# A tower of mixer, ternary layer, sparse attention and int8 feed-forward

A Trainium2 kernel in raw Bass, and a series of changes to it. Each change is traced through the code, then its result is given.

The kernel sends eight samples of 256 tokens through a mixer, a ternary layer, a 16-head attention whose weights are `Relu` of score minus threshold, and an int8 gated feed-forward. In attention the tensor engine forms queries, keys, scores, transposed weights, values and projection in PSUM banks, the scalar engine copies most of them to SBUF and forms the weights, the vector engine finds the thresholds and adds the residual, and the Pool engine supplies reciprocal square roots. The loop is pipelined: while the scores of sample i are made, the weights of sample j = i - 1 are applied. Semaphores that count per sample or per head order the engines, and a chain semaphore orders the vector engine's own steps. SBUF buffers of different phases share one arena, `room`, and `attention(B)` repeats the attention with full rows if a sum of weights exceeds its tolerance.

## The inputs

The reference program's inputs, by name, type and shape:

~~~text
x: int32 [8, 256]
L0_tok_symbol_table: float32 [250, 256]
L0_tok_level_emb: float32 [4, 256]
L0_tok_prec_emb: float32 [7, 256]
L0_tok_scale_weights: float32 [5]
L0_tok_freq_adjust: float32 [128]
L0_tok_comb_weights: float32 [5]
L0_attn_w: float32 [256]
L0_attn_u: float32 [256]
L0_attn_mix_k: float32 [256]
L0_attn_mix_v: float32 [256]
L0_attn_mix_r: float32 [256]
L0_attn_Wk: float32 [256, 256]
L0_attn_Wv: float32 [256, 256]
L0_attn_Wr: float32 [256, 256]
L0_attn_Wo: float32 [256, 256]
L0_ffn_w1: float32 [1024, 256]
L0_ffn_conv_w: float32 [1024, 1, 3]
L0_ffn_conv_b: float32 [1024]
L0_ffn_w2: float32 [256, 1024]
L1_attn_w_attn: float32 [256, 768]
L1_attn_b_attn: float32 [768]
L1_attn_w_proj: float32 [256, 256]
L1_attn_b_proj: float32 [256]
L1_ffn_clip_x: float32 [1]
L1_ffn_clip_down: float32 [1]
L1_ffn_w_gate: float32 [704, 256]
L1_ffn_w_up: float32 [704, 256]
L1_ffn_w_down: float32 [256, 704]
~~~

## The kernel

This version passes the check below. Parts that the changes do not touch are left out, as marked.

~~~python
from contextlib import ExitStack
import numpy as np
import concourse.bass as bass
from concourse import mybir
F32, BF16, I32 = mybir.dt.float32, mybir.dt.bfloat16, mybir.dt.int32
ALU, ACT, AX = mybir.AluOpType, mybir.ActivationFunctionType, mybir.AxisListType
P = 128
B, S, D = 8, 256, 256
TT = S // P
DC = D // P
V = 250
HID, HC = 1024, 8
H, HD = 16, 16
SLOT = 32
QC = H * SLOT // P
FF, FC = 704, 6
CH = 4
NCAND = 8 * CH
ROWS = H * TT
FULL_NEWTON = 20
GROUPS = ((0, 10), (10, 16))
SUM_TOL = 2.0 ** -15
NEWTON = 4
MAGIC = 12582912.0
NEG = -1e30
EPS = 1e-5
ATTN_SCALE = 0.25
TWO_PI_HI, TWO_PI_MID, TWO_PI_LO = 6.28125, 0.0019350051879882812, 3.0199157663e-07
class Chain:
    def __init__(self, eng, sem):
        self.eng, self.sem, self.base, self.n, self.total = eng, sem, 0, 0, 0
    def enter(self, i, per, times):
        self.total += self.n
        self.base = self.total + i * per
        self.n, self.per, self.times = 0, per, times
    def leave(self):
        assert self.n == self.per, (self.n, self.per)
        self.total += self.per * self.times
        self.base, self.n = self.total, 0
    def inc(self, ins):
        ins.then_inc(self.sem, 1)
        self.n += 1
    def sync(self):
        self.eng.wait_ge(self.sem, self.base + self.n)
    def step(self, ins):
        self.inc(ins)
        self.sync()
    def sync_apart(self, scratch):
        self.sync()
        self.inc(self.eng.memset(scratch, 0.0))
DEBUG = None
def tower(nc, d, out):
    ctx = ExitStack()
    with ctx:
        def sb(name, shape, dt=F32):
            return ctx.enter_context(nc.sbuf_tensor(name, shape, dt))
        def sem(name):
            return ctx.enter_context(nc.semaphore(name))
        bank = [ctx.enter_context(nc.psum_tensor(f"bank{i}", [P, 512], F32)) for i in range(8)]
        class Arena:
            def __init__(self, tensor):
                self.tensor, self.at = tensor, 0
            def take(self, shape, dt=F32):
                n = int(np.prod(shape))
                words = n if dt == F32 else n // 2
                ap = self.tensor[:, self.at:self.at + words]
                self.at += words
                assert self.at <= self.tensor.shape[1], self.at
                if dt != F32:
                    ap = ap.bitcast(dt)
                if len(shape) > 1:
                    names = " ".join(f"d{i}" for i in range(len(shape)))
                    ap = ap.rearrange(f"p ({names}) -> p {names}", **{f"d{i}": n for i, n in enumerate(shape)})
                return ap
            def back(self, at=0):
                self.at = at
        ident = sb("ident", [P, P])
# ... lines 78 to 131 left out
        ternary = sb("ternary", [P, HID * D // P])
        early = Arena(ternary[:])
        w1q = early.take([DC, HID], BF16)
        w2q = early.take([HC, D], BF16)
        wguf = [w[:, 0:FC * D].rearrange("p (n d) -> p n d", n=FC)
                for w in (wkvr[:].rearrange("p j c d -> p (j c d)"), ternary[:])]
        conv = sb("conv", [P, HC, 4])
# ... lines 139 to 153 left out
        cmax = room.take([S])
        room.back()
        wqk = sb("wqk", [P, 2, DC, H * SLOT])
        wv = sb("wv", [P, DC, D])
        bqk = sb("bqk", [P, 2, QC])
        v_bias = sb("v_bias", [P, D])
        wproj = sb("wproj", [P, QC, D])
        b_proj = sb("b_proj", [P, D])
        inv_k = sb("inv_k", [P, 2, 8])
        xTg = room.take([DC, S])
        qT = room.take([QC, S])
        kT_s = room.take([QC, S])
        vA = room.take([TT, H * SLOT])
        z = room.take([H, 3 * P])
        thresholds_at = room.at
        cand = room.take([ROWS, NCAND])
        cdiff = room.take([2, ROWS, NCAND])
        csum = room.take([ROWS, 8])
        creset = room.take([ROWS, 8])
        crow = room.take([ROWS, 8])
        tau = room.take([ROWS])
        tstep = room.take([4, ROWS])
        ntau = room.take([ROWS])
        weights = room.take([4, 3 * P])
        PT = room.take([4, 3 * P])
        yT = room.take([QC, S])
        flag = sb("flag", [1, 1], I32)
        sums = sb("sums", [P, B])
        amax4 = sb("amax4", [P, B + 4])
        room.back()
        gus = sb("gus", [P, 2, FC])
        guinv = sb("guinv", [P, 2, FC])
        room.back(thresholds_at)
        guq = room.take([2, FC, D], BF16)
        gusx = sb("gusx", [P, 2, FC])
        ds = sb("ds", [P, 2, DC])
        wguT = sb("wguT", [P, DC, 2 * FC * P], BF16)
        wdT = sb("wdT", [P, FC, D], BF16)
        wdq = room.take([DC, FC * P], BF16)
        ds_row = sb("ds_row", [P, D])
        clips = sb("clips", [P, 2])
        glob = sb("glob", [P, 8])
        room.back()
        gated = room.take([FC, B * S])
        TB = 512
        xq4T = room.take([DC, TB], BF16)
        sg = room.take([2, TB])
        gq = room.take([FC, TB], BF16)
        outb = room.take([2, 4, D])
        xr = outb[:, 0]
        NTB = B * S // TB
# ... lines 205 to 250 left out
        f_cmaxT = sem("f_cmaxT")
        f_s2 = sem("f_s2")
        f_s2r = sem("f_s2r")
        f_hq = sem("f_hq")
        f_o = sem("f_o")
        f_h = sem("f_h")
        g_var = sem("g_var")
        g_rstd = sem("g_rstd")
        g_xn = sem("g_xn")
        g_xT = sem("g_xT")
        g_xTs = sem("g_xTs")
        g_q = sem("g_q")
        g_k = sem("g_k")
        g_v = sem("g_v")
        g_qs = sem("g_qs")
        g_ks = sem("g_ks")
        g_vs = sem("g_vs")
        g_s = sem("g_s")
        g_z = sem("g_z")
        g_tau = sem("g_tau")
        g_p = sem("g_p")
        g_pT = sem("g_pT")
        g_pTs = sem("g_pTs")
        g_y = sem("g_y")
        g_ys = sem("g_ys")
        g_o = sem("g_o")
        g_h = sem("g_h")
        g_flag = sem("g_flag")
        newton_chain = sem("newton_chain")
# ... lines 280 to 299 left out
        LD_TOK, LD_W, LD_LATE = 16 * 13, 16 * 15, 16 * 2
# ... lines 301 to 333 left out
        def _(pool):
            pool.memset(neg_half[:], -0.5).then_inc(ones_set, 1)
            pool.wait_ge(ones_set, 1)
            def mixer_rsqrt(b):
                pool.wait_ge(a_var, b + 1)
                pool.tensor_tensor(rstd[:], veps[:], neg_half[:], ALU.pow).then_inc(a_rstd, 1)
            def ternary_rsqrt(b):
                pool.wait_ge(f_var, b + 1)
                pool.tensor_tensor(rstd_f[:], veps_f[:], neg_half[:], ALU.pow).then_inc(f_rstd, 1)
# ... lines 343 to 346 left out
            ternary_rsqrt(B - 1)
            def attention(first):
                def rsqrt(n):
                    pool.wait_ge(g_var, n)
                    pool.tensor_tensor(rstd[:], veps[:], neg_half[:], ALU.pow).then_inc(g_rstd, 1)
                with pool.Fori(0, 2 * B) as n:
                    rsqrt(n + (2 * first + 1))
# ... lines 354 to 359 left out
        def _(act):
# ... lines 361 to 367 left out
            def mixer_transposed(b):
                act.wait_ge(a_xT, b + 1)
                act.activation(xT[:, :, 1:S + 1], bank[0][:].rearrange("p (c s) -> p c s", c=DC),
                               ACT.Copy).then_inc(a_xTs, 1)
            def mixer_exponentials(b):
                for j, e in enumerate((e1, e2, e3, e4)):
                    act.wait_ge(a_t[j], b + 1)
                    act.activation(e[:], e[:], ACT.Exp).then_inc(a_e[j], 1)
                act.wait_ge(a_r, b + 1)
                act.activation(er[:], bank[3][:].rearrange("p (c s) -> p c s", c=DC), ACT.Exp,
                               scale=-1.0).then_inc(a_e[4], 1)
            def ternary_transposed(b):
                act.wait_ge(f_xqT, b + 1)
                act.activation(xqT[:], bank[7][:, 0:S].bitcast(BF16).rearrange("p (c s) -> p c s", c=DC),
                               ACT.Copy).then_inc(f_xqTs, 1)
                act.activation(dq_row[:], bank[7][:, S:2 * S], ACT.Copy).then_inc(f_dqr, 1)
            def middle_tap(b):
                act.wait_ge(f_deq, b + 1)
                for m in range(HC):
                    tap = act.activation(cv[:, m, :], hidT[:, m, 1:S + 1], ACT.Identity,
                                         bias=conv[:, m, 3:4], scale=conv[:, m, 1:2])
                tap.then_inc(f_tap, 1)
            def silu(b):
                act.wait_ge(f_conv, b + 1)
                act.activation(cv[:], cv[:], ACT.Silu).then_inc(f_silu, 1)
# ... lines 393 to 403 left out
            def queries_keys(i):
                act.wait_ge(g_xT, i + 1)
                act.activation(xTg[:], bank[2][:].rearrange("p (c s) -> p c s", c=DC), ACT.Copy)\
                   .then_inc(g_xTs, 1)
                for first, ready, dst, scale, done in ((0, g_q, qT, ATTN_SCALE, g_qs), (2, g_k, kT_s, 1.0, g_ks)):
                    act.wait_ge(ready, i + 1)
                    for m in range(QC):
                        ins = act.activation(dst[:, m, :], bank[first + m // 2][:, (m % 2) * S:(m % 2 + 1) * S],
                                             ACT.Identity, bias=bqk[:, first // 2, m:m + 1], scale=scale)
                    ins.then_inc(done, 1)
            def scores(i, n):
                act.wait_ge(g_s, i * H + (n + 1))
                act.activation(z[:, n, :], bank[2 + n % 2][:, 0:3 * P], ACT.Copy).then_inc(g_z, 1)
            def weigh(i, n):
                act.wait_ge(g_tau, i * len(GROUPS) + (1 if n < GROUPS[0][1] else 2))
                if n >= 4:
                    act.wait_ge(g_pT, i * H + (n - 3))
                for t, lo, hi in ((0, 0, P), (1, P, 3 * P)):
                    ins = act.activation(weights[:, n % 4, lo:hi], z[:, n, lo:hi], ACT.Relu,
                                         bias=ntau[:, 2 * n + t:2 * n + t + 1])
                ins.then_inc(g_p, 1)
            def transposed(i, n):
                act.wait_ge(g_pT, i * H + (n + 1))
                act.activation(PT[:, n % 4, :], bank[n % 2][:, 0:3 * P], ACT.Copy).then_inc(g_pTs, 1)
            def outputs(i, m):
                act.wait_ge(g_y, i * QC + (m + 1))
                act.activation(yT[:, m, :], bank[5 + m % 2][:, 0:S], ACT.Copy).then_inc(g_ys, 1)
            def heads(i, j):
                if j is not None:
                    weigh(j, 0)
                    weigh(j, 1)
                for n in range(H):
                    if j is not None:
                        if n + 2 < H:
                            weigh(j, n + 2)
                        transposed(j, n)
                        if n % 4 == 2 and n > 4:
                            outputs(j, n // 4 - 1)
                    if i is not None:
                        scores(i, n)
                if j is not None:
                    outputs(j, QC - 1)
            def attention(first):
                queries_keys(first)
                heads(first, None)
                with act.Fori(0, B - 1) as b:
                    queries_keys(b + (first + 1))
                    heads(b + (first + 1), b + first)
                heads(None, first + B - 1)
            attention(0)
            act.wait_ge(g_flag, 1)
# ... lines 455 to 458 left out
            with act.Fori(0, NTB) as tb:
                act.wait_ge(i_xT, tb + 1)
                for m in range(DC):
                    ins = act.activation(xq4T[:, m, :], bank[m][:], ACT.Identity, bias=iota[:, 3:4])
                ins.then_inc(i_xTs, 1)
                for m in range(FC):
                    act.wait_ge(i_g, tb * FC + (m + 1))
                    if m >= 2:
                        act.wait_ge(i_gu, tb * FC + (m - 1))
                    act.activation(sg[:, m % 2, :], bank[2 + m % 2][:], ACT.Silu, scale=gusx[:, 0, m:m + 1])\
                       .then_inc(i_sg, 1)
        @block.tensor
        def _(pe_):
# ... lines 472 to 492 left out
            def mixer_transposes(b):
                pe_.wait_ge(a_xn, b + 1)
                for t in range(TT):
                    for c in range(DC):
                        mm = pe_.transpose(bank[0][:, c * S + t * P:c * S + (t + 1) * P],
                                           xn[:, t, c * P:(c + 1) * P], ident[:])
                mm.then_inc(a_xT, 1)
# ... lines 500 to 508 left out
            def mixer_output(b):
                pe_.wait_ge(a_rw, b + 1)
                for t in range(TT):
                    for c in range(DC):
                        mm = pe_.matmul(bank[0][:, t * D:(t + 1) * D], rw[:, c, t * P:(t + 1) * P],
                                        wkvr[:, 3, c, :], start=(c == 0), stop=(c == DC - 1))
                mm.then_inc(a_o, 1)
# ... lines 516 to 536 left out
            def token_maxima(b):
                pe_.wait_ge(f_cmax, b + 1)
                for t in range(TT):
                    mm = pe_.transpose(bank[4][:, t * P:(t + 1) * P], cmax[:, t * P:(t + 1) * P], ident[:])
                mm.then_inc(f_cmaxT, 1)
            def token_scales(b):
                pe_.wait_ge(f_s2, b + 1)
                for t in range(TT):
                    mm = pe_.transpose(bank[5][:, t * P:(t + 1) * P],
                                       qscale[:, t:t + 1].broadcast_to([P, P]), ident[:])
                mm.then_inc(f_s2r, 1)
            def ternary_output(b):
                pe_.wait_ge(f_hq, b + 1)
                for t in range(TT):
                    for m in range(HC):
                        mm = pe_.matmul(bank[6][:, t * D:(t + 1) * D], hq[:, m, t * P:(t + 1) * P],
                                        w2q[:, m, :], start=(m == 0), stop=(m == HC - 1))
                mm.then_inc(f_o, 1)
# ... lines 555 to 558 left out
            pe_.wait_ge(f_sum, 1)
            pe_.matmul(bank[7][:, 0:2], ones[:], wsum[:, 0:2], start=True, stop=True).then_inc(f_mean, 1)
            pe_.wait_ge(f_w, 1)
            with pe_.Fori(0, B - 1) as b:
# ... lines 563 to 573 left out
            token_maxima(B - 1)
            token_scales(B - 1)
            ternary_output(B - 1)
            def queries_keys(i, behind):
                pe_.wait_ge(g_xn, i + 1)
                if behind:
                    pe_.wait_ge(g_z, i * H)
                for t in range(TT):
                    for c in range(DC):
                        mm = pe_.transpose(bank[2][:, c * S + t * P:c * S + (t + 1) * P],
                                           xn[:, t, c * P:(c + 1) * P], ident[:])
                mm.then_inc(g_xT, 1)
                pe_.wait_ge(g_xTs, i + 1)
                for j, done in ((0, g_q), (1, g_k)):
                    for m in range(QC):
                        for c in range(DC):
                            mm = pe_.matmul(bank[2 * j + m // 2][:, (m % 2) * S:(m % 2 + 1) * S],
                                            wqk[:, j, c, m * P:(m + 1) * P], xTg[:, c, :],
                                            start=(c == 0), stop=(c == DC - 1))
                    mm.then_inc(done, 1)
            def scores(i, n):
                if n == 0:
                    pe_.wait_ge(g_ks, i + 1)
                if n >= 2:
                    pe_.wait_ge(g_z, i * H + (n - 1))
                r, m, o = slice(SLOT * (n % 4), SLOT * (n % 4) + HD), n // 4, bank[2 + n % 2]
                pe_.matmul(o[:, 0:P], qT[r, m, 0:P], kT_s[r, m, 0:P], start=True, stop=False,
                           skip_group_check=True)
                pe_.matmul(o[:, P:3 * P], qT[r, m, P:2 * P], kT_s[r, m, :], start=False, stop=False,
                           skip_group_check=True)
                pe_.matmul(o[:, 0:P], ident16[:], mask[:], start=False, stop=False, skip_group_check=True)
                pe_.matmul(o[:, 2 * P:3 * P], ident16[:], mask[:], start=False, stop=True,
                           skip_group_check=True).then_inc(g_s, 1)
            def transposed(j, n):
                pe_.wait_ge(g_p, j * H + (n + 1))
                if n == 0:
                    pe_.wait_ge(g_qs, j + 1)
                for k in range(3):
                    mm = pe_.transpose(bank[n % 2][:, k * P:(k + 1) * P], weights[:, n % 4, k * P:(k + 1) * P],
                                       ident[:])
                mm.then_inc(g_pT, 1)
            def values(j, n):
                m = n // 4
                if n == 0:
                    pe_.wait_ge(g_vs, j + 1)
                if n % 4 == 0 and m >= 2:
                    pe_.wait_ge(g_ys, j * QC + (m - 1))
                pe_.wait_ge(g_pTs, j * H + (n + 1))
                o, pT = bank[5 + m % 2][SLOT * (n % 4):SLOT * (n % 4 + 1), 0:S], PT[:, n % 4, :]
                pe_.matmul(o, vA[:, 0, n * SLOT:(n + 1) * SLOT], pT[:, 0:2 * P], start=True, stop=False,
                           skip_group_check=True)
                mm = pe_.matmul(o[:, P:2 * P], vA[:, 1, n * SLOT:(n + 1) * SLOT], pT[:, 2 * P:3 * P],
                                start=False, stop=True, skip_group_check=True)
                if n % 4 == 3:
                    mm.then_inc(g_y, 1)
            def projection(j):
                pe_.wait_ge(g_ys, j * QC + QC)
                for t in range(TT):
                    for m in range(QC):
                        mm = pe_.matmul(bank[4][:, t * D:(t + 1) * D], yT[:, m, t * P:(t + 1) * P],
                                        wproj[:, m, :], start=(m == 0), stop=(m == QC - 1))
                mm.then_inc(g_o, 1)
            def new_values(i):
                for t in range(TT):
                    for c in range(DC):
                        mm = pe_.matmul(bank[7][:, t * D:(t + 1) * D], xTg[:, c, t * P:(t + 1) * P],
                                        wv[:, c, :], start=(c == 0), stop=(c == DC - 1))
                mm.then_inc(g_v, 1)
            def attention(first):
                queries_keys(first, False)
                for n in range(H):
                    scores(first, n)
                new_values(first)
                with pe_.Fori(0, B - 1) as b:
                    i, j = b + (first + 1), b + first
                    queries_keys(i, True)
                    for n in range(H):
                        transposed(j, n)
                        scores(i, n)
                        if n >= 1:
                            values(j, n - 1)
                    values(j, H - 1)
                    new_values(i)
                    projection(j)
                j = first + B - 1
                for n in range(H):
                    transposed(j, n)
                    if n >= 1:
                        values(j, n - 1)
                values(j, H - 1)
                projection(j)
            attention(0)
            pe_.wait_ge(w_q8, 1)
            for c in range(DC):
                for n in range(2 * FC):
                    pe_.transpose(bank[2 * c + n // 8][:].bitcast(BF16)[:, (n % 8) * P:(n % 8 + 1) * P],
                                  guq[:, n // FC, n % FC, c * P:(c + 1) * P], ident16[:])
                for n in range(FC):
                    at = (n % 4) * D + c * P
                    pe_.transpose(bank[5 + n // 4][:].bitcast(BF16)[:, at:at + P],
                                  wdq[:, c, n * P:(n + 1) * P], ident16[:])
                mm = pe_.transpose(bank[7][:, c * P:(c + 1) * P], ds[:, 0, c:c + 1].broadcast_to([P, P]),
                                   ident[:])
            mm.then_inc(w_q8T, 1)
            pe_.wait_ge(i_col, 1)
            pe_.transpose(bank[7][0:1, 0:P], glob[:, 3:4], ident[:]).then_inc(i_row, 1)
            pe_.wait_ge(g_flag, 1)
            redo = pe_.value_load(flag[0:1, 0:1], min_val=0, max_val=1)
            with pe_.If(redo > 0):
                attention(B)
            def turn(n):
                pe_.wait_ge(i_col, n + 1)
                pe_.transpose(bank[7][0:1, 0:P], glob[:, 3:4], ident[:]).then_inc(i_row, 1)
                pe_.wait_ge(i_max, n)
                pe_.matmul(bank[7][:, P:P + 1], ones[0:1, :], glob[0:1, 1:2], start=True, stop=True)\
                   .then_inc(i_all, 1)
            turn(1)
            with pe_.Fori(0, NTB) as tb:
                pe_.wait_ge(i_x, tb + 1)
# ... lines 693 to 697 left out
                pe_.wait_ge(i_xTs, tb + 1)
                for m in range(FC):
                    if m >= 2:
                        pe_.wait_ge(i_gu, tb * FC + (m - 1))
                    for k, (first, done) in enumerate(((2, i_g), (4, i_u))):
                        for c in range(DC):
                            mm = pe_.matmul(bank[first + m % 2][:],
                                            wguT[:, c, (k * FC + m) * P:(k * FC + m + 1) * P], xq4T[:, c, :],
                                            start=(c == 0), stop=(c == DC - 1))
                        mm.then_inc(done, 1)
            turn(2)
            for tb in range(NTB):
                pe_.wait_ge(j_gq, tb + 1)
# ... lines 711 to 717 left out
        def _(dve):
# ... lines 719 to 798 left out
            def mixer_tokens(b):
                tok = tok_bc[:, bass.ds(b * S, S)]
                inc(dve.tensor_scalar(onehot[:, 0, :], tok, iota[:, 0:1], None, ALU.is_equal))
                dve.tensor_scalar(onehot[:, 1, :], tok, iota[:, 1:2], None, ALU.is_equal).then_inc(a_onehot, 1)
# ... lines 803 to 814 left out
            def mixer_norm(b):
                dve.wait_ge(a_rstd, b + 1)
                for t in range(TT):
                    xn_ins = dve.tensor_scalar(xn[:, t, :], h[:, bass.ds(b * TT + t, 1), :], mv[:, t, 0:1],
                                               rstd[:, t:t + 1], ALU.subtract, ALU.mult)
                xn_ins.then_inc(a_xn, 1)
# ... lines 821 to 874 left out
            def mixer_residual(b):
                hb = h[:, bass.ds(b * TT, TT), :]
                dve.wait_ge(a_o, b + 1)
                inc(dve.tensor_tensor(hb, hb, bank[0][:].rearrange("p (t n) -> p t n", t=TT), ALU.add))
# ... lines 879 to 924 left out
            def hidden_maxima(b):
                dve.wait_ge(f_silu, b + 1)
                dve.tensor_reduce(cmax[:], cv[:].rearrange("p m s -> p s m"), AX.X, ALU.max,
                                  apply_absolute_value=True).then_inc(f_cmax, 1)
            def hidden_scales(b):
                dve.wait_ge(f_cmaxT, b + 1)
                step(dve.tensor_reduce(amax[:], bank[4][:, 0:S].rearrange("p (t s) -> p t s", t=TT), AX.X,
                                       ALU.max))
                step(dve.tensor_scalar(amax[:], amax[:], 1e-5, 1.0 / 127.0, ALU.max, ALU.mult))
                dve.reciprocal(qscale[:], amax[:]).then_inc(f_s2, 1)
                inc(dve.tensor_scalar(dq[:], amax[:], wsum[:, 3:4], None, ALU.mult))
            def hidden_quantise(b):
                dve.wait_ge(f_s2r, b + 1)
                step(dve.tensor_tensor(cv[:], cv[:], bank[5][:, 0:S].unsqueeze(1).broadcast_to([P, HC, S]),
                                       ALU.mult))
                step(dve.tensor_scalar(cv[:], cv[:], MAGIC, None, ALU.add))
                dve.tensor_scalar(hq[:], cv[:], MAGIC, 127.0, ALU.subtract, ALU.min).then_inc(f_hq, 1)
            def ternary_residual(b):
                dve.wait_ge(f_o, b + 1)
                for t in range(TT):
                    ht = h[:, bass.ds(b * TT + t, 1), :]
                    last = dve.scalar_tensor_tensor(ht, bank[6][:, t * D:(t + 1) * D], dq[:, t:t + 1], ht,
                                                    ALU.mult, ALU.add)
                last.then_inc(f_h, 1)
# ... lines 949 to 957 left out
            dve.tensor_reduce(wsum[:, 1:2], w2f[:], AX.XY, ALU.add,
                              apply_absolute_value=True).then_inc(f_sum, 1)
            dve.wait_ge(f_mean, 1)
            step(dve.tensor_scalar(wsum[:, 2:4], bank[7][:, 0:2], 1.0 / (HID * D), 1e-5, ALU.mult, ALU.max))
# ... lines 962 to 968 left out
            PER_AF = 54
# ... lines 970 to 996 left out
            inc(dve.tensor_scalar(bqk[:, 0, :], bqk[:, 0, :], ATTN_SCALE, None, ALU.mult))
            inc(dve.memset(vA, 0.0))
            sync()
            inc(dve.memset(vA.rearrange("p t (h n) -> p t h n", h=H)[:, :, :, HD], 1.0))
            inc(dve.tensor_copy(crow, inv_k[:, 0:1, :].broadcast_to([P, ROWS, 8])))
            inc(dve.tensor_copy(creset, inv_k[:, 1:2, :].broadcast_to([P, ROWS, 8])))
            ready = dve.memset(amax4[:], 0.0)
            inc(ready)
            sync()
            flat = lambda ap: ap.rearrange("p a b -> p (a b)")
            def norm(c, src, dst, b, n):
                inc, sync = c.inc, c.sync
                for t in range(TT):
                    inc(dve.bn_stats(stats[:, t, :], src[:, bass.ds(b * TT + t, 1), :]))
                c.sync_apart(waited)
                for t in range(TT):
                    inc(dve.bn_aggr(mv[:, t, :], stats[:, t, :]))
                sync()
                dve.tensor_scalar(veps[:], mv[:, :, 1], EPS, None, ALU.add).then_inc(g_var, 1)
                dve.wait_ge(g_rstd, n)
                for t in range(TT):
                    ins = dve.tensor_scalar(dst(t), src[:, bass.ds(b * TT + t, 1), :], mv[:, t, 0:1],
                                            rstd[:, t:t + 1], ALU.subtract, ALU.mult)
                return ins
            PER_G = 14 + len(GROUPS) * (7 + 7 * NEWTON)
            newton = Chain(dve, newton_chain)
            def full_rows(group, b, times):
                count = group[1] - group[0]
                with dve.Fori(0, FULL_NEWTON) as k:
                    with dve.Fori(0, count) as turn:
                        n = turn + group[0]
                        newton.enter((b * FULL_NEWTON + k) * count + turn, 13, times * FULL_NEWTON * count)
                        for t, lo, hi in ((0, 0, P), (1, P, 3 * P)):
                            zt = z[:, bass.ds(n, 1), lo:hi].rearrange("p a s -> p (a s)")
                            above, over_it = (flat(cdiff[:, v])[:, 0:hi - lo] for v in range(2))
                            tr = tau[:, bass.ds(2 * n + t, 1)]
                            newton.inc(dve.tensor_scalar(above, zt, tr, tr, ALU.max, ALU.subtract))
                            newton.step(dve.tensor_scalar(over_it, zt, tr, None, ALU.is_gt))
                            dve.tensor_reduce(tstep[:, 0, t:t + 1], above, AX.X, ALU.add)
                            newton.step(dve.tensor_reduce(tstep[:, 1, t:t + 1], over_it, AX.X, ALU.add))
                            newton.step(dve.reciprocal(tstep[:, 2, t:t + 1], tstep[:, 1, t:t + 1]))
                            newton.step(dve.scalar_tensor_tensor(tstep[:, 0, t:t + 1], tstep[:, 0, t:t + 1], 1.0,
                                                                 tstep[:, 2, t:t + 1], ALU.subtract, ALU.mult))
                            newton.step(dve.tensor_tensor(tr, tr, tstep[:, 0, t:t + 1], ALU.add))
                        newton.inc(dve.memset(waited, 0.0))
                        newton.leave()
            def candidates(i, hd):
                if hd % 2 == 0:
                    dve.wait_ge(g_z, i * H + (hd + 2))
                    dve.memset(wait_scratch[:, hd // 2 + 1:hd // 2 + 2], 0.0)
                for t, part in ((0, z[:, hd, 0:P]), (1, z[:, hd, P:3 * P])):
                    strided = part.rearrange("p (k c) -> p c k", c=CH)
                    for j in range(CH):
                        mx = dve.max(cand[:, 2 * hd + t, 8 * j:8 * j + 8], strided[:, j, :])
                return mx
            def group_tau(c, group, general, turn, turns):
                step, inc, sync = c.step, c.inc, c.sync
                rows = slice(TT * group[0], TT * group[1])
                cd, cs, tr = cand[:, rows], csum[:, rows], tau[:, rows]
                diff, ts = cdiff[:, :, rows], tstep[:, :, rows]
                parts = cd.rearrange("p r (c k) -> p r k c", c=CH)
                inc(dve.tensor_reduce(cs, parts, AX.X, ALU.add))
                inc(dve.tensor_reduce(ts[:, 0, :], parts[:, :, 0, :], AX.X, ALU.max))
                sync()
                step(dve.tensor_tensor_scan(flat(cs), flat(creset[:, rows]), flat(cs), 0.0, ALU.mult, ALU.add))
                step(dve.scalar_tensor_tensor(cs, cs, 1.0, crow[:, rows], ALU.subtract, ALU.mult))
                step(dve.tensor_reduce(tr, cs, AX.X, ALU.max))
                step(dve.scalar_tensor_tensor(tr, ts[:, 0, :], 1.0, tr, ALU.subtract, ALU.max))
                for _ in range(NEWTON):
                    step(dve.tensor_tensor(diff[:, 0], cd, tr.unsqueeze(2).broadcast_to(list(cd.shape)),
                                           ALU.subtract))
                    inc(dve.tensor_scalar(diff[:, 1], diff[:, 0], 0.0, None, ALU.is_gt))
                    step(dve.tensor_scalar(diff[:, 0], diff[:, 0], 0.0, None, ALU.max))
                    step(dve.tensor_reduce(ts[:, 0:2, :], diff, AX.X, ALU.add))
                    step(dve.reciprocal(ts[:, 2, :], ts[:, 1, :]))
                    step(dve.scalar_tensor_tensor(ts[:, 0, :], ts[:, 0, :], 1.0, ts[:, 2, :],
                                                  ALU.subtract, ALU.mult))
                    step(dve.tensor_tensor(tr, tr, ts[:, 0, :], ALU.add))
                if general:
                    c.sync_apart(waited)
                    full_rows(group, turn, turns)
                dve.tensor_scalar(ntau[:, rows], tr, -1.0, None, ALU.mult).then_inc(g_tau, 1)
            def thresholds(c, b, i, n, general, turn, turns):
                step, inc, sync = c.step, c.inc, c.sync
                hb = h[:, bass.ds(b * TT, TT), :]
                dve.wait_ge(g_xT, i + 1)
                inc(dve.tensor_tensor(h3[:, bass.ds(b * TT, TT), :], hb,
                                      b_proj[:].unsqueeze(1).broadcast_to([P, TT, D]), ALU.add))
                if n is not None:
                    norm(c, h, lambda t: xn[:, t, :], b + 1, n).then_inc(g_xn, 1)
                for group in GROUPS:
                    for hd in range(*group):
                        mx = candidates(i, hd)
                    inc(mx)
                    sync()
                    group_tau(c, group, general, turn, turns)
            def keep_values(i):
                dve.wait_ge(g_v, i + 1)
                for t in range(TT):
                    ins = dve.tensor_tensor(vA[:, t, :].rearrange("p (h n) -> p h n", h=H)[:, :, 0:HD],
                                            bank[7][:, t * D:(t + 1) * D].rearrange("p (h n) -> p h n", h=H),
                                            v_bias[:].rearrange("p (h n) -> p h n", h=H), ALU.add)
                ins.then_inc(g_vs, 1)
            def residual(c, b, i, n):
                dve.wait_ge(g_ys, i * QC + QC)
                dve.tensor_reduce(sums[:, bass.ds(b, 1)], yT, AX.XY, ALU.max)
                dve.wait_ge(g_o, i + 1)
                hb = h3[:, bass.ds(b * TT, TT), :]
                c.step(dve.tensor_tensor(hb, hb, bank[4][:].rearrange("p (t n) -> p t n", t=TT), ALU.add))
                c.sync_apart(waited)
                c.inc(norm(c, h3, lambda t: xn4[:, bass.ds(b * TT + t, 1), :], b, n))
                c.sync()
                dve.tensor_reduce(amax4[:, bass.ds(b, 1)], xn4[:, bass.ds(b * TT, TT), :], AX.XY, ALU.max,
                                  apply_absolute_value=True).then_inc(g_h, 1)
            def int8_weights():
                dve.wait_ge(ld_late, LD_LATE)
                for k in range(2):
                    inc(dve.tensor_reduce(gus[:, k], wguf[k], AX.X, ALU.max, apply_absolute_value=True))
                step(dve.tensor_reduce(ds[:, 0, :], wdf[:], AX.X, ALU.max, apply_absolute_value=True))
                for scale, inverse in ((gus[:], guinv[:]), (ds[:, 0, :], ds[:, 1, :])):
                    step(dve.tensor_scalar(scale, scale, 1e-30, 1.0 / 127.0, ALU.max, ALU.mult))
                    step(dve.reciprocal(inverse, scale))
                for k in range(2):
                    for n in range(FC):
                        inc(dve.tensor_scalar(wguf[k][:, n, :], wguf[k][:, n, :], guinv[:, k, n:n + 1],
                                              MAGIC, ALU.mult, ALU.add))
                for m in range(DC):
                    inc(dve.tensor_scalar(wdf[:, m, :], wdf[:, m, :], ds[:, 1, m:m + 1], MAGIC,
                                          ALU.mult, ALU.add))
                sync()
                for k in range(2):
                    dve.tensor_scalar(guq[:, k], wguf[k], MAGIC, 127.0, ALU.subtract, ALU.min)
                dve.tensor_scalar(wdq, wdf[:], MAGIC, 127.0, ALU.subtract, ALU.min).then_inc(w_q8, 1)
            def attention(c, first, general):
                norm(c, h, lambda t: xn[:, t, :], 0, 2 * first + 1).then_inc(g_xn, 1)
                thresholds(c, 0, first, 2 * first + 2, general, 0, 1)
                keep_values(first)
                turns = B - 2
                with dve.Fori(0, turns) as b:
                    c.enter(b, PER_G + (len(GROUPS) if general else 0), turns)
                    thresholds(c, b + 1, b + (first + 1), 2 * b + (2 * first + 3), general, b, turns)
                    residual(c, b, b + first, 2 * b + (2 * first + 4))
                    keep_values(b + (first + 1))
                    c.leave()
                thresholds(c, B - 1, first + B - 1, None, general, 0, 1)
                residual(c, B - 2, first + B - 2, 2 * first + 2 * B - 1)
                keep_values(first + B - 1)
                if not general:
                    int8_weights()
                residual(c, B - 1, first + B - 1, 2 * first + 2 * B)
            attention(c, 0, False)
            dve.wait_ge(w_q8T, 1)
            for m in range(DC):
                inc(dve.tensor_copy(wguT[:, m, 0:8 * P], bank[2 * m][:].bitcast(BF16)))
                inc(dve.tensor_copy(wguT[:, m, 8 * P:12 * P], bank[2 * m + 1][:, 0:2 * P].bitcast(BF16)))
            inc(dve.tensor_copy(wdT[:, 0:4, :].rearrange("p a b -> p (a b)"), bank[5][:].bitcast(BF16)))
            inc(dve.tensor_copy(wdT[:, 4:6, :].rearrange("p a b -> p (a b)"), bank[6][:, 0:D].bitcast(BF16)))
            inc(dve.tensor_copy(ds_row[:], bank[7][:, 0:D]))
            sync()
            step(dve.tensor_reduce(glob[:, 0:1], sums[:], AX.X, ALU.max))
            dve.tensor_tensor(glob[:, 3:4], glob[:, 0:1], iota[:, 2:3], ALU.mult).then_inc(i_col, 1)
            dve.wait_ge(i_row, 1)
            step(dve.tensor_reduce(glob[0:1, 1:2], bank[7][0:1, 0:P], AX.X, ALU.max))
            dve.tensor_scalar(flag[:], glob[0:1, 1:2], 1.0 + SUM_TOL, None, ALU.is_gt).then_inc(g_flag, 1)
            dve.wait_ge(g_flag, 1)
            redo = dve.value_load(flag[0:1, 0:1], min_val=0, max_val=1)
            again = Chain(dve, again_chain)
            with dve.If(redo > 0):
                attention(again, B, True)
            dve.wait_ge(clip_exp, 1)
            dve.wait_ge(g_h, B)
            step(dve.tensor_scalar(clips[:], clips[:], 1.0, None, ALU.add))
            step(dve.reciprocal(clips[:], clips[:]))
            step(dve.tensor_scalar(clips[:], clips[:], 1.0 / 127.0, None, ALU.mult))
            def everywhere(n, src):
                step(dve.tensor_reduce(glob[:, 0:1], src, AX.X, ALU.max))
                dve.tensor_copy(glob[:, 3:4], glob[:, 0:1]).then_inc(i_col, 1)
                dve.wait_ge(i_row, n + 1)
                dve.tensor_reduce(glob[0:1, 1:2], bank[7][0:1, 0:P], AX.X, ALU.max).then_inc(i_max, 1)
                dve.wait_ge(i_all, n)
                step(dve.tensor_copy(glob[:, 2:3], bank[7][:, P:P + 1]))
# ... lines 1178 to 1181 left out
            PER_I = 2
            with dve.Fori(0, NTB) as tb:
                c.enter(tb, PER_I, NTB)
                step(dve.tensor_scalar(xr, xn4[:, bass.ds(tb * 4, 4), :], glob[:, 5:6], 127.0, ALU.mult, ALU.min))
                dve.tensor_scalar(xr, xr, -128.0, MAGIC, ALU.max, ALU.add).then_inc(i_x, 1)
                for m in range(FC):
                    dve.wait_ge(i_u, tb * FC + (m + 1))
                    dve.wait_ge(i_sg, tb * FC + (m + 1))
                    dve.scalar_tensor_tensor(gated[:, m, bass.ds(tb * TB, TB)], bank[4 + m % 2][:],
                                             gusx[:, 1, m:m + 1], sg[:, m % 2, :], ALU.mult, ALU.mult)\
                       .then_inc(i_gu, 1)
                dve.wait_ge(i_gu, tb * FC + FC)
                inc(dve.tensor_reduce(amax4[:, bass.ds(tb, 1)], gated[:, :, bass.ds(tb * TB, TB)], AX.XY, ALU.max,
                                      apply_absolute_value=True))
# ... lines 1196 to 1201 left out
            def unload(tb):
# ... lines 1203 to 1210 left out
                sync()
                dve.tensor_tensor(ob, ob, h3[:, 4 * tb:4 * tb + 4, :], ALU.add).then_inc(j_out, 1)
            for tb in range(NTB):
                gt = gated[:, :, tb * TB:(tb + 1) * TB]
# ... lines 1215 to 1222 left out
def _chunks(a, n=P):
    return np.ascontiguousarray(a.reshape(-1, n, a.shape[-1]).transpose(1, 0, 2))
def _constants():
# ... lines 1226 to 1250 left out
    }
def _padded(a, axis, n=SLOT):
    a = np.moveaxis(a, axis, -1)
    out = np.zeros(a.shape[:-1] + (H, n), a.dtype)
    out[..., :HD] = a.reshape(a.shape[:-1] + (H, HD))
    return np.moveaxis(out.reshape(a.shape[:-1] + (H * n,)), -1, axis)
# ... lines 1257 to 1284 left out
def kernel(**inputs):
# ... lines 1286 to 1290 left out
    for name, a in {**_layout(host), **_constants()}.items():
        a = np.ascontiguousarray(a)
        arrays[f"in_{name}"] = a
        d[name] = nc.dram_tensor(f"in_{name}", a.shape, mybir.dt.from_np(a.dtype), kind="ExternalInput").ap()
    out = nc.dram_tensor("out_0", (B, S, D), F32, kind="ExternalOutput").ap()
# ... lines 1296 to 1299 left out
~~~

## The check

Each version is built for the chip and then run in the instruction-level simulator with its race detector on. The run must end, and the outputs must be finite and agree with the reference within bounds. A version can fail by a data race (a PSUM bank conflict among them), a semaphore race, a deadlock, NaN or inf, wrong values, a read of memory that it has not written, or a refusal by the build. The simulator fills memory that was never written with NaN and refuses most reads of bytes that still belong to an earlier tile.

## Change 1, to the kernel above

~~~diff
--- before.py
+++ after.py
@@ -257,6 +257,7 @@
         g_var = sem("g_var")
         g_rstd = sem("g_rstd")
         g_xn = sem("g_xn")
+        g_pre = sem("g_pre")
         g_xT = sem("g_xT")
         g_xTs = sem("g_xTs")
         g_q = sem("g_q")
@@ -641,21 +642,24 @@
                 mm.then_inc(g_v, 1)
             def attention(first):
                 queries_keys(first, False)
+                new_values(first)
                 for n in range(H):
                     scores(first, n)
-                new_values(first)
                 with pe_.Fori(0, B - 1) as b:
                     i, j = b + (first + 1), b + first
                     queries_keys(i, True)
+                    pe_.wait_ge(g_pre, i + 1)
+                    pe_.wait_ge(g_vs, i)
+                    new_values(i)
                     for n in range(H):
                         transposed(j, n)
                         scores(i, n)
                         if n >= 1:
                             values(j, n - 1)
                     values(j, H - 1)
-                    new_values(i)
                     projection(j)
                 j = first + B - 1
+                pe_.wait_ge(g_h, j)
                 for n in range(H):
                     transposed(j, n)
                     if n >= 1:
@@ -1018,7 +1022,7 @@
                     ins = dve.tensor_scalar(dst(t), src[:, bass.ds(b * TT + t, 1), :], mv[:, t, 0:1],
                                             rstd[:, t:t + 1], ALU.subtract, ALU.mult)
                 return ins
-            PER_G = 14 + len(GROUPS) * (7 + 7 * NEWTON)
+            PER_G = 13 + len(GROUPS) * (7 + 7 * NEWTON)
             newton = Chain(dve, newton_chain)
             def full_rows(group, b, times):
                 count = group[1] - group[0]
@@ -1076,27 +1080,31 @@
                     c.sync_apart(waited)
                     full_rows(group, turn, turns)
                 dve.tensor_scalar(ntau[:, rows], tr, -1.0, None, ALU.mult).then_inc(g_tau, 1)
-            def thresholds(c, b, i, n, general, turn, turns):
+            def keep_values(i, behind):
+                dve.wait_ge(g_v, i + 1)
+                if behind:
+                    dve.wait_ge(g_y, i * QC)
+                for t in range(TT):
+                    ins = dve.tensor_tensor(vA[:, t, :].rearrange("p (h n) -> p h n", h=H)[:, :, 0:HD],
+                                            bank[7][:, t * D:(t + 1) * D].rearrange("p (h n) -> p h n", h=H),
+                                            v_bias[:].rearrange("p (h n) -> p h n", h=H), ALU.add)
+                ins.then_inc(g_vs, 1)
+            def thresholds(c, b, i, n, behind, general, turn, turns):
                 step, inc, sync = c.step, c.inc, c.sync
                 hb = h[:, bass.ds(b * TT, TT), :]
                 dve.wait_ge(g_xT, i + 1)
-                inc(dve.tensor_tensor(h3[:, bass.ds(b * TT, TT), :], hb,
-                                      b_proj[:].unsqueeze(1).broadcast_to([P, TT, D]), ALU.add))
+                dve.tensor_tensor(h3[:, bass.ds(b * TT, TT), :], hb,
+                                  b_proj[:].unsqueeze(1).broadcast_to([P, TT, D]), ALU.add).then_inc(g_pre, 1)
                 if n is not None:
                     norm(c, h, lambda t: xn[:, t, :], b + 1, n).then_inc(g_xn, 1)
                 for group in GROUPS:
                     for hd in range(*group):
                         mx = candidates(i, hd)
                     inc(mx)
+                    if group[1] == H:
+                        keep_values(i, behind)
                     sync()
                     group_tau(c, group, general, turn, turns)
-            def keep_values(i):
-                dve.wait_ge(g_v, i + 1)
-                for t in range(TT):
-                    ins = dve.tensor_tensor(vA[:, t, :].rearrange("p (h n) -> p h n", h=H)[:, :, 0:HD],
-                                            bank[7][:, t * D:(t + 1) * D].rearrange("p (h n) -> p h n", h=H),
-                                            v_bias[:].rearrange("p (h n) -> p h n", h=H), ALU.add)
-                ins.then_inc(g_vs, 1)
             def residual(c, b, i, n):
                 dve.wait_ge(g_ys, i * QC + QC)
                 dve.tensor_reduce(sums[:, bass.ds(b, 1)], yT, AX.XY, ALU.max)
@@ -1129,18 +1137,15 @@
                 dve.tensor_scalar(wdq, wdf[:], MAGIC, 127.0, ALU.subtract, ALU.min).then_inc(w_q8, 1)
             def attention(c, first, general):
                 norm(c, h, lambda t: xn[:, t, :], 0, 2 * first + 1).then_inc(g_xn, 1)
-                thresholds(c, 0, first, 2 * first + 2, general, 0, 1)
-                keep_values(first)
+                thresholds(c, 0, first, 2 * first + 2, False, general, 0, 1)
                 turns = B - 2
                 with dve.Fori(0, turns) as b:
                     c.enter(b, PER_G + (len(GROUPS) if general else 0), turns)
-                    thresholds(c, b + 1, b + (first + 1), 2 * b + (2 * first + 3), general, b, turns)
+                    thresholds(c, b + 1, b + (first + 1), 2 * b + (2 * first + 3), True, general, b, turns)
                     residual(c, b, b + first, 2 * b + (2 * first + 4))
-                    keep_values(b + (first + 1))
                     c.leave()
-                thresholds(c, B - 1, first + B - 1, None, general, 0, 1)
+                thresholds(c, B - 1, first + B - 1, None, True, general, 0, 1)
                 residual(c, B - 2, first + B - 2, 2 * first + 2 * B - 1)
-                keep_values(first + B - 1)
                 if not general:
                     int8_weights()
                 residual(c, B - 1, first + B - 1, 2 * first + 2 * B)
~~~

The change issues new_values before the scores, moves keep_values into thresholds, and adds g_pre, with further waits on g_vs, g_y and g_h. Two things are to be checked: whether residual is done with yT and bank[4] before outputs and projection write them for the next sample, and whether keep_values overwrites vA only after the previous sample's values have read it, without a circular wait.

On the vector engine `residual` of sample j stands after `thresholds` of j+1 and before `thresholds` of j+2. That queue is strict FIFO, as the Trainium skill's PSUM page states, and the `bank[4]` read is an awaited `c.step`. The h3 addition of sample i brings g_pre to i+1. `values` and `projection` of sample j+1 run in the trip with i = j+2, behind `pe_.wait_ge(g_pre, i + 1)`, hence behind residual of j; `outputs` follows through g_y. For sample 7, `pe_.wait_ge(g_h, j)` asks for 7, which residual of sample 6 gives.

`keep_values(i, True)` awaits g_v of i+1 and g_y of 4i. `values` raises g_y at heads 3, 7, 11 and 15, so 4i covers every earlier read of vA. Those reads need g_vs of i and g_tau of sample i-1, both from `thresholds` of i-1, so none waits for `keep_values` of i. `pe_.wait_ge(g_vs, i)` needs `keep_values` of i-1, and the h3 addition waits for the g_xT already given and stands behind residual of i-2; what those wait for on the tensor engine was issued before this trip. No circle closes. PER_G loses the one chain increment that became g_pre.

Verdict: it passes the check.

Result: the version passed the check.

## Change 2, to the kernel above

~~~diff
--- before.py
+++ after.py
@@ -183,8 +183,8 @@
         room.back()
         gus = sb("gus", [P, 2, FC])
         guinv = sb("guinv", [P, 2, FC])
-        room.back(thresholds_at)
-        guq = room.take([2, FC, D], BF16)
+        late = Arena(z.rearrange("p a b -> p (a b)"))
+        guq = late.take([2, FC, D], BF16)
         gusx = sb("gusx", [P, 2, FC])
         ds = sb("ds", [P, 2, DC])
         wguT = sb("wguT", [P, DC, 2 * FC * P], BF16)
~~~

The change places guq in the memory of z, and wdq, still taken from room, now starts at the beginning of room. Two things are to be checked: whether every read of xTg and qT under wdq has ended before int8_weights writes it, and whether every weigh that reads the part of z under guq has ended before int8_weights writes it.

`wdq` takes 2·768 bf16, which is 768 words from word 0 of `room`: all 512 words of xTg and the first 256 of qT, its m = 0 slice. Their last readers are scores(7, 0) to scores(7, 3) and new_values(7). `keep_values(first + B - 1)` waits for g_v of 8, which new_values(7) raises after those scores; matmuls complete in program order, by the Trainium skill's TensorE page. `int8_weights` follows that wait, so this place holds.

`guq` takes 2·6·256 bf16, or 1536 words, and a head of z has 384, so guq covers heads 0 to 3. Their last readers are weigh(7, 0) to weigh(7, 3) in `heads(None, first + B - 1)`, which the scalar engine starts after outputs(6, 3). The vector engine's last wait on the scalar engine before `int8_weights` is in residual of sample 6: g_ys of 6·4+4 = 28, raised by outputs(6, 3) itself. Inside, `int8_weights` awaits only ld_late and its own chain. The write `guq[:, k]` with k = 0 can therefore land on head 0 while weigh(7, 0) is still reading it, which is a data race.

Verdict: it fails with a data race.

Result: the version failed with a data race.

~~~text
RaceCondition: Single-core race (core 0)
WRITE(work) without proper synchronization with prior op READ(work) which is Activation instruction #704, but this WRITE is only synchronized with Activation instructions through #703.
Prior Instruction I-511 : ACT Activation wait:S[g_tau]>=15 out=[dt.float32@work_set+13760:[[19872, 128], [1, 128]]] in=[dt.float32@work_set+3584:[[19872, 128], [1, 128]], dt.float32@work_set+13728:[[19872, 128], [1, 1]], 1, 0] func=ActivationFunctionType.Relu 
[cut]
~~~

## Change 3, on top of change 1

~~~diff
--- before.py
+++ after.py
@@ -657,9 +657,9 @@
                         if n >= 1:
                             values(j, n - 1)
                     values(j, H - 1)
+                    new_values(i)
                     projection(j)
                 j = first + B - 1
-                pe_.wait_ge(g_h, j)
                 for n in range(H):
                     transposed(j, n)
                     if n >= 1:
~~~

The change adds a call of new_values(i) before projection(j) in the tensor engine's loop and removes the wait on g_h after the loop. Two things are to be checked: whether residual has finished reading bank[4] and yT before the last sample's projection and outputs write them, and whether keep_values has finished with bank[7] before the added new_values(i) writes it.

`residual` of sample 6 stands on the vector engine after `thresholds` of sample 7. After the loop, values(7, 0) waits for g_vs of 8, and `weigh` for g_tau of 15 and 16; all three are raised inside `thresholds` of sample 7, before that residual. With `pe_.wait_ge(g_h, j)` gone, outputs(7, 0) can overwrite yT, and projection(7) bank[4], while residual of sample 6 reads them. That is a fault, but it lies behind all seven trips.

In the first trip i = 1 and j = 0. new_values(0) left g_v at 1 and the early new_values(1) raises it to 2. Head 15 of `values(j, H - 1)` raises g_y to 4, and the added new_values(1) is the next work on the tensor engine. keep_values(1, True) awaits g_v of 2 and g_y of 4, and both are raised by matmuls ahead of the added call. The vector engine can then read bank[7] while the tensor engine writes the same bank on all 128 partitions. No wait stands between them, and the Trainium skill's PSUM page makes that a collision. It is met in trip 0, before the other fault.

Verdict: it fails with a data race.

Result: the version failed with a data race.

~~~text
PsumBankConflict: PSUM bank conflict (core 0): DVE READ(bank7) and the earlier PE WRITE(bank7) both use PSUM bank 7, partitions 0-31, and nothing orders them: the earlier instruction is PE instruction #903 and engine DVE is only synchronized with PE instructions through #899. Two engines may not access one 2048-byte PSUM bank within the same 32-partition quadrant at the same time, reads included and whether or not their bytes overlap (here partitions 0-127 on PE and 0-127 on DVE): the bank is one single-ported RAM per partition and the hardware does not arbitrate. On trn2 the NEFF runs to completion and NRT reports TRAINIUM_NC_ERROR_TYPE_PSUM_COLLISION (NRT_EXEC_COMPLETED_WITH_ERR, code 1004), a colliding read can return corrupted data and a colliding Activation or DVE write is mostly dropped; measured for every pairing of a PE write, an Activation read or write and a DVE read or write in one block, clean across quadrants and across banks. Order the two with a semaphore wait, or put them on different banks. (neuron-cc's scheduler fences such pairs, in a pass concourse does not run; Tile serializes the accesses to each PSUM bank.)
[cut]
~~~

## Change 4, to the kernel above

~~~diff
--- before.py
+++ after.py
@@ -630,7 +630,7 @@
                 pe_.wait_ge(g_ys, j * QC + QC)
                 for t in range(TT):
                     for m in range(QC):
-                        mm = pe_.matmul(bank[4][:, t * D:(t + 1) * D], yT[:, m, t * P:(t + 1) * P],
+                        mm = pe_.matmul(bank[6][:, t * D:(t + 1) * D], yT[:, m, t * P:(t + 1) * P],
                                         wproj[:, m, :], start=(m == 0), stop=(m == QC - 1))
                 mm.then_inc(g_o, 1)
             def new_values(i):
@@ -670,7 +670,7 @@
                                   guq[:, n // FC, n % FC, c * P:(c + 1) * P], ident16[:])
                 for n in range(FC):
                     at = (n % 4) * D + c * P
-                    pe_.transpose(bank[5 + n // 4][:].bitcast(BF16)[:, at:at + P],
+                    pe_.transpose(bank[4 + n // 4][:].bitcast(BF16)[:, at:at + P],
                                   wdq[:, c, n * P:(n + 1) * P], ident16[:])
                 mm = pe_.transpose(bank[7][:, c * P:(c + 1) * P], ds[:, 0, c:c + 1].broadcast_to([P, P]),
                                    ident[:])
@@ -1102,7 +1102,7 @@
                 dve.tensor_reduce(sums[:, bass.ds(b, 1)], yT, AX.XY, ALU.max)
                 dve.wait_ge(g_o, i + 1)
                 hb = h3[:, bass.ds(b * TT, TT), :]
-                c.step(dve.tensor_tensor(hb, hb, bank[4][:].rearrange("p (t n) -> p t n", t=TT), ALU.add))
+                c.step(dve.tensor_tensor(hb, hb, bank[6][:].rearrange("p (t n) -> p t n", t=TT), ALU.add))
                 c.sync_apart(waited)
                 c.inc(norm(c, h3, lambda t: xn4[:, bass.ds(b * TT + t, 1), :], b, n))
                 c.sync()
~~~

The change moves the projection result that residual adds from bank[4] to bank[6], and the transposes of wdq from bank[5] and bank[6] to bank[4] and bank[5]. Two things are to be checked: whether residual has read bank[6] before values writes it for the next sample, and whether the copies into wdT read the banks that hold the transposes of wdq.

`bank[5 + m % 2]` makes head 4 the first head whose `values` writes bank[6]. values(j+1, 0) waits for g_vs of j+2, which `keep_values` of j+1 raises, and on the vector engine that call follows `residual` of j, whose bank[6] read is an awaited `c.step`. Before that, `projection` waits for g_ys of 4j+4, so `outputs` has emptied bank[6]. This place holds.

`bank[4 + n // 4]` puts the wdq transposes n = 0 to 3 in bank[4] and n = 4, 5 in the first 256 words of bank[5]. The copies are unchanged: `wdT[:, 0:4, :]` reads bank[5] and so begins with blocks 4 and 5, a wrong value that only the output comparison would show; the printed lines do not show what the last 256 words of bank[5] hold. `wdT[:, 4:6, :]` reads `bank[6][:, 0:D].bitcast(BF16)`. The guq transposes use banks 0 to 3 and ds uses bank 7, so these words still hold the fp32 result of projection(7). Each word is read as two bf16 numbers, the lower one made of mantissa bits. Its eight exponent bits are all ones in roughly one word of 256, and the copy reads 128·256 = 32768 words. It reads NaN.

Verdict: it produces NaN or inf.

Result: the version produced NaN or inf.

~~~text
NonfiniteError: bank6 has 129 nan elements, 0.19683837890625%
~~~
